# A change to a kernel

A Trainium2 kernel in raw Bass. Each change is traced through the code before it is run; then its result is given, and at the end why.

## The inputs

The reference program's inputs, by name, type and shape:

~~~text
x: float32 [16, 100, 256]
ctx_1024: float32 [16, 361, 256]
g_xattn: float32 [2]
g_ffn: float32 [2]
L0_xattn_Wq: float32 [256, 256]
L0_xattn_bq: float32 [256]
L0_xattn_Wk: float32 [256, 256]
L0_xattn_bk: float32 [256]
L0_xattn_Wv: float32 [256, 256]
L0_xattn_bv: float32 [256]
L0_xattn_Wo: float32 [256, 256]
L0_xattn_bo: float32 [256]
L0_ffn_router_w: float32 [8, 256]
L0_ffn_w1: float32 [8, 1024, 256]
L0_ffn_b1: float32 [8, 1024]
L0_ffn_w2: float32 [8, 256, 1024]
L0_ffn_b2: float32 [8, 256]
L1_xattn_Wqkv: float32 [256, 768]
L1_xattn_bqkv: float32 [768]
L1_xattn_Wqkv_aux: float32 [256, 768]
L1_xattn_bqkv_aux: float32 [768]
L1_xattn_Wo: float32 [256, 256]
L1_xattn_bo: float32 [256]
L1_xattn_g: float32 [16]
L1_ffn_sW1: float32 [1, 256, 1024]
L1_ffn_sb1: float32 [1, 1024]
L1_ffn_sW2: float32 [1, 1024, 256]
L1_ffn_sb2: float32 [1, 256]
L1_ffn_rW1: float32 [15, 256, 512]
L1_ffn_rb1: float32 [15, 512]
L1_ffn_rW2: float32 [15, 512, 256]
L1_ffn_rb2: float32 [15, 256]
L1_ffn_gW: float32 [256, 15]
L1_ffn_gb: float32 [15]
~~~

## The kernel

This version passes the check below. Parts that the changes do not touch are left out, as marked.

~~~python
from contextlib import ExitStack
from dataclasses import dataclass
from typing import Callable
import concourse.bass as bass
from concourse import mybir
F32 = mybir.dt.float32
F16 = mybir.dt.float16
BF16 = mybir.dt.bfloat16
I32 = mybir.dt.int32
U32 = mybir.dt.uint32
ACT = mybir.ActivationFunctionType
ALU = mybir.AluOpType
AX = mybir.AxisListType.X
XY = mybir.AxisListType.XY
P = 128
B, T, D = 16, 100, 256
S = 361
H, DH = 16, 16
KC = D // P
CHUNKS = [(0, 121), (121, 120), (241, 120)]
NJ = len(CHUNKS)
# ... lines 22 to 24 left out
STACK = PARTS * DH
EPS = 1e-5
def on(b):
    return not isinstance(b, int) or 0 <= b < B
def need(eng, sem, value):
    if not isinstance(value, int) or value > 0:
        eng.wait_ge(sem, value)
def heads(ap):
    return ap.rearrange("p (h d) -> p h d", d=DH)
# ... lines 34 to 47 left out
    with nc.Block() as block:
        @block.sync
        def _(sp):
            for stage in stages:
                stage.sync(sp)
        @block.gpsimd
        def _(pool):
            for stage in stages:
                stage.gpsimd(pool)
        @block.vector
        def _(dve):
            for stage in stages:
                stage.vector(dve)
        @block.scalar
        def _(act):
            for stage in stages:
                stage.scalar(act)
        @block.tensor
        def _(pe):
            for stage in stages:
                stage.tensor(pe)
class Pool:
    def __init__(self, nc, ctx, stage):
        self.nc, self.ctx, self.stage = nc, ctx, stage
        self.allocated = []
    def close(self):
        self.nc.clear_and_free_semaphores(self.allocated)
        self.nc.all_engine_barrier()
    def sb(self, name, shape, dt=F32):
        return self.ctx.enter_context(self.nc.sbuf_tensor(f"{self.stage}_{name}", shape, dt))
    def ps(self, name, shape, dt=F32):
        return self.ctx.enter_context(self.nc.psum_tensor(f"{self.stage}_{name}", shape, dt))
    def sem(self, name):
        self.allocated.append(self.nc.alloc_semaphore(f"{self.stage}_{name}"))
        return self.allocated[-1]
    def sems(self, name):
        return [self.sem(f"{name}{i}") for i in range(2)]
class Constants:
    def __init__(self, nc, m, g_xattn, g_ffn):
        self.ident = m.sb("ident", [P, P])
        self.gates = m.sb("gates", [P, 4])
        self.tanhs = m.sb("tanhs", [P, 4])
        self.mhalf = m.sb("mhalf", [P, 1])
        self.zeroed, self.built, self.loaded, self.squashed = (m.sem(n) for n in ("zeroed", "built", "loaded", "squashed"))
        self.g_xattn, self.g_ffn = g_xattn, g_ffn
    def build(self, pool):
        pool.memset(self.ident[:, :], 0.0).then_inc(self.zeroed, 1)
        pool.wait_ge(self.zeroed, 1)
        pool.affine_select(out=self.ident[:, :], in_=self.ident[:, :], compare_op=ALU.not_equal, fill=1.0,
                           base=0, pattern=[[-1, P]], channel_multiplier=1).then_inc(self.built, 1)
        pool.memset(self.mhalf[:, :], -0.5).then_inc(self.built, 1)
        pool.wait_ge(self.built, 2)
    def load(self, sp):
        sp.dma_start(self.gates[:, 0:2], self.g_xattn.partition_broadcast(P)).then_inc(self.loaded, 16)
        sp.dma_start(self.gates[:, 2:4], self.g_ffn.partition_broadcast(P)).then_inc(self.loaded, 16)
    def squash(self, act):
        act.wait_ge(self.loaded, 32)
        act.activation(self.tanhs[:, :], self.gates[:, :], ACT.Tanh).then_inc(self.squashed, 1)
def attend0(nc, m, consts, psum, xs, prep, x_in, ctxT, Wq, bq, Wk, bk, Wv, bv, Wo, bo):
    ident, mhalf, tanhg = consts.ident, consts.mhalf, consts.tanhs[:, 0:1]
    GB, NG = 4, B // 4
    STRIPS, HALVES, PAIRS = 4, 2, 3
    HH = H // HALVES
    HS = H // STRIPS
    NC = 3
    T2, T4 = T // 2, T // 4
    wq, wk, wv = (m.sb(n, [P, KC, D]) for n in ("wq", "wk", "wv"))
    wo = m.sb("wo", [P, KC, D])
    bqs, bks = m.sb("bq", [P, KC]), m.sb("bk", [P, KC])
    bvb, bob = m.sb("bv", [P, D]), m.sb("bo", [P, D])
    own = m.sb("own", [P, 2])
    bqm = m.sb("bqm", [P, KC, 2])
    identb = m.sb("identb", [P, P], BF16)
    stats, mv = m.sb("stats", [T, B, 6]), m.sb("mv", [T, B, 2])
    var, r0, newt, rstd = (m.sb(n, [T, B]) for n in ("var", "r0", "newt", "rstd"))
    ctxt = [m.sb(f"ctx{i}", [P, KC, S]) for i in range(NC)]
    xhat = [m.sb(f"xhat{i}", [T, D]) for i in range(2)]
# ... lines 125 to 131 stand in the diff
    den, rden = m.sb("den", [P, NJ * H]), m.sb("rden", [P, NJ * H])
    negmax = m.sb("negmax", [P, HALVES, HH], BF16)
    oT = m.sb("oT", [P, KC * T])
    ps_s, ps_r = psum[:, 0:2 * PAIRS, :], psum[:, 2 * PAIRS:2 * PAIRS + 2, :]
    x_loaded = [m.sem(f"x_loaded{g}") for g in range(NG)]
    wk_loaded, wq_loaded, wv_loaded, wo_loaded = (m.sem(n) for n in ("wk_loaded", "wq_loaded", "wv_loaded", "wo_loaded"))
    ctx_loaded = [m.sem(f"ctx_loaded{i}") for i in range(NC)]
    cleared, masks_set, scaled = m.sem("cleared"), m.sem("masks_set"), m.sem("scaled")
    moments_step, var_ready, root_ready, newton_step = (m.sem(n) for n in ("moments_step", "var_ready", "root_ready", "newton_step"))
    xhat_ready = m.sem("xhat_ready")
# ... lines 142 to 148 stand in the diff
    x_ready = taken["out"]
    STEPS = range(-1, B + 4)
    ring = [(n, pair_at(t) if off is None else t + off) for t in STEPS for n, off in ORDER
            if (pair_at(t) is not None if off is None else on(t + off))]
    ring_at = {use: i for i, use in enumerate(ring)}
    def ring_bank(name, b):
        return ps_r[:, ring_at[name, b] % 2, :]
    def score_pair(t, j, half):
        p = (2 * (t * NJ + j) + half) % PAIRS
        return ps_s[:, 2 * p:2 * p + 2, :]
    def sync(sp):
        def load_context(b):
            need(sp, ready["value01"], b - NC + 1)
            sp.dma_start(ctxt[b % NC][:, :, :], ctxT[b].rearrange("(c p) s -> p c s", p=P)).then_inc(ctx_loaded[b % NC], 16)
        def load_weights(w, src, bias, bias_src, loaded):
            sp.dma_start(w[:, :, :], src.rearrange("(c p) n -> p c n", p=P)).then_inc(loaded, 16)
            with nc.allow_non_contiguous_dma("one bias a partition"):
                sp.dma_start(bias[:, :], bias_src.rearrange("(c p) -> p c", p=P)).then_inc(loaded, 16)
        def load_x(g):
            sp.dma_start(xs[:, g * GB:(g + 1) * GB, :], x_in[g * GB:(g + 1) * GB].rearrange("b t d -> t b d")).then_inc(x_loaded[g], 16)
        load_x(0)
        load_context(0)
        load_weights(wk, Wk, bks, bk, wk_loaded)
        load_weights(wq, Wq, bqs, bq, wq_loaded)
        sp.dma_start(wv[:, :, :], Wv.rearrange("(c p) n -> p c n", p=P)).then_inc(wv_loaded, 16)
        sp.dma_start(bvb[:, :], bv.partition_broadcast(P)).then_inc(wv_loaded, 16)
        load_context(1)
        sp.dma_start(bob[:, :], bo.partition_broadcast(P)).then_inc(wo_loaded, 16)
        sp.dma_start(wo[:, :, :], Wo.rearrange("(c p) n -> p c n", p=P)).then_inc(wo_loaded, 16)
        consts.load(sp)
        load_context(2)
        for g in range(1, NG):
            load_x(g)
        prep.load(sp)
        for t in range(B + 4):
            if t + NC < B:
                load_context(t + NC)
            p = pair_at(t + 1)
            if p is not None:
                prep.keep(sp, p)
    def gpsimd(pool):
        def root(g):
            at = slice(g * GB, (g + 1) * GB)
            pool.wait_ge(var_ready, g + 1)
            pool.tensor_tensor(r0[:, at], var[:, at], mhalf[0:T, :].to_broadcast([T, GB]), ALU.pow).then_inc(root_ready, 1)
        def halve(t, j):
            r, n = CHUNKS[j][1], t * NJ + j
            p = probs[t % 2][0:r, j]
            pool.wait_ge(exp_done, HALVES * (n + 1))
            need(pool, sum4_done, n)
            pool.tensor_tensor(sum2[0:r, :, :], p[:, :, 0:T2], p[:, :, T2:T], ALU.add).then_inc(sum2_done, 1)
            pool.wait_ge(sum2_done, n + 1)
            need(pool, den_done, n)
            pool.tensor_tensor(sum4[0:r, :, :], sum2[0:r, :, 0:T4], sum2[0:r, :, T4:T2], ALU.add).then_inc(sum4_done, 1)
        def bias_x(b):
            pool.wait_ge(xhat_ready, b + 1)
            pool.wait_ge(scaled, 1)
            pool.tensor_tensor(xs[:, b, :], xs[:, b, :], bob[0:T, :], ALU.add).then_inc(x_biased, 1)
# ... lines 207 to 213 stand in the diff
        for t in range(B + 4):
            if on(t):
                bias_x(t)
                halve(t, 0)
                halve(t, 1)
            p = pair_at(t + 2)
            if p is not None:
                prep.root(pool, p)
            if on(t):
                halve(t, 2)
            if t % GB == 0 and t // GB + 1 < NG:
                root(t // GB + 1)
    def vector(dve):
        def moments(g):
            dve.wait_ge(x_loaded[g], 16)
            for b in range(g * GB, (g + 1) * GB):
                last = dve.bn_stats(stats[:, b, :], xs[:, b, :])
            last.then_inc(moments_step, 1)
            dve.wait_ge(moments_step, 2 * g + 1)
            for b in range(g * GB, (g + 1) * GB):
                last = dve.bn_aggr(mv[:, b, :], stats[:, b, :])
            last.then_inc(moments_step, 1)
            dve.wait_ge(moments_step, 2 * g + 2)
            at = slice(g * GB, (g + 1) * GB)
            dve.tensor_scalar(var[:, at], mv[:, at, 1], EPS, None, ALU.add).then_inc(var_ready, 1)
        def newton(g):
            at = slice(g * GB, (g + 1) * GB)
            dve.wait_ge(var_ready, g + 1)
            dve.wait_ge(root_ready, g + 1)
            dve.tensor_tensor(newt[:, at], r0[:, at], r0[:, at], ALU.mult).then_inc(newton_step, 1)
            dve.wait_ge(newton_step, 4 * g + 1)
            dve.tensor_tensor(newt[:, at], newt[:, at], var[:, at], ALU.mult).then_inc(newton_step, 1)
            dve.wait_ge(newton_step, 4 * g + 2)
            dve.tensor_scalar(newt[:, at], newt[:, at], -0.5, 1.5, ALU.mult, ALU.add).then_inc(newton_step, 1)
            dve.wait_ge(newton_step, 4 * g + 3)
            dve.tensor_tensor(rstd[:, at], r0[:, at], newt[:, at], ALU.mult).then_inc(newton_step, 1)
        def normed(b):
            dve.wait_ge(newton_step, 4 * (b // GB + 1))
            need(dve, ready["xT"], b - 1)
            dve.tensor_scalar(xhat[b % 2][:, :], xs[:, b, :], mv[:, b, 0:1], rstd[:, b:b + 1],
                              ALU.subtract, ALU.mult).then_inc(xhat_ready, 1)
        def maxima(t, j):
            r, n = CHUNKS[j][1], t * NJ + j
            dve.wait_ge(scores_ready, n + 1)
            for half in range(HALVES):
                by_head = score_pair(t, j, half)[0:r, :, 0:HS * T].rearrange("p s (h t) -> p s h t", t=T)
                dve.tensor_reduce(negmax[0:r, half, :].rearrange("p (s h) -> p s h", h=HS), by_head, AX, ALU.max,
                                  negate=True).then_inc(max_done, 1)
        def sums(t, j):
            r, n = CHUNKS[j][1], t * NJ + j
            dve.wait_ge(sum4_done, n + 1)
            need(dve, rden_ready, t)
            dve.tensor_reduce(den[0:r, j * H:(j + 1) * H], sum4[0:r, :, :], AX, ALU.add).then_inc(den_done, 1)
        def scale_v(t):
            dve.wait_ge(den_done, (t + 1) * NJ)
            need(dve, vn_ready, t)
            dve.reciprocal(rden[:, :], den[:, :]).then_inc(rden_ready, 1)
            dve.wait_ge(rden_ready, t + 1)
            dve.wait_ge(taken["value2"], t + 1)
            dve.wait_ge(taken["value01"], t + 1)
# ... lines 274 to 293 stand in the diff
            dve.wait_ge(x_biased, t + 1)
            dve.scalar_tensor_tensor(out=xs[:, t, :], in0=ring_bank("out", t)[0:T, 0:D], scalar=tanhg[0:T, 0:1],
                                     in1=xs[:, t, :], op0=ALU.mult, op1=ALU.add).then_inc(x_ready, 1)
        moments(0)
        dve.wait_ge(consts.built, 2)
        strips = ident[:, :].rearrange("p (r x) -> p r x", x=2 * DH)
        dve.tensor_reduce(own[:, 0:1], strips[:, :, 0:DH], XY, ALU.add)
        dve.tensor_reduce(own[:, 1:2], strips[:, :, DH:2 * DH], XY, ALU.add).then_inc(masks_set, 1)
        dve.tensor_copy(identb[:, :], ident[:, :]).then_inc(masks_set, 1)
        newton(0)
        normed(0)
        dve.wait_ge(masks_set, 2)
        dve.tensor_scalar(own[:, :], own[:, :], DH ** -0.5, None, ALU.mult).then_inc(masks_set, 1)
        dve.wait_ge(masks_set, 3)
        dve.wait_ge(wq_loaded, 32)
# ... lines 309 to 315 stand in the diff
        dve.wait_ge(wo_loaded, 32)
        dve.wait_ge(consts.squashed, 1)
        dve.tensor_scalar(bob[:, :], bob[:, :], tanhg[:, 0:1], None, ALU.mult).then_inc(scaled, 1)
        for t in range(B + 4):
            if on(t - 2):
                residual(t - 2)
# ... lines 322 to 334 stand in the diff
                    if (t + 2) % GB == 0:
                        newton((t + 2) // GB)
                    normed(t + 2)
            p = pair_at(t + 2)
            if p is not None:
                dve.wait_ge(x_ready, 2 * p + 2)
                prep.moments(dve, p)
            p = pair_at(t + 1)
            if p is not None:
# ... lines 344 to 352 stand in the diff
                prep.take_logits(dve, p, ring_bank("logits", p)).then_inc(taken["logits"], 1)
    def scalar(act):
        def take_xT(b):
            act.wait_ge(ready["xT"], b + 1)
            need(act, ready["query"], b - 1)
            act.activation(xT[b % 2][:, :, :], ring_bank("xT", b)[:, 0:KC * T].rearrange("p (c t) -> p c t", c=KC), ACT.Copy).then_inc(taken["xT"], 1)
        def take_k(b, i):
            name = ("key0", "key1")[i]
            act.wait_ge(ready[name], b + 1)
            need(act, scores_ready, NJ * (b - 1))
            act.activation(kT[b % 2][:, i, :], ring_bank(name, b)[:, 0:S], ACT.Identity, bias=bks[:, i:i + 1]).then_inc(taken[name], 1)
        def take_q(b):
            act.wait_ge(ready["query"], b + 1)
            act.wait_ge(masks_set, 4)
            need(act, scores_ready, NJ * (b - 1))
            for i in range(KC):
                for a in range(2):
                    last = act.activation(qz[b % 2][:, i, a, :], ring_bank("query", b)[:, i * T:(i + 1) * T], ACT.Identity,
                                          bias=bqm[:, i, a:a + 1], scale=own[:, a:a + 1])
            last.then_inc(taken["query"], 1)
        def exponents(t, j):
            r, n = CHUNKS[j][1], t * NJ + j
            need(act, ready["sum"], t - 1)
            for half in range(HALVES):
                act.wait_ge(shift_done, n * HALVES + half + 1)
                act.activation(probs[t % 2][0:r, j, half * HH:(half + 1) * HH, :].rearrange("p (s h) t -> p s (h t)", s=2),
                               score_pair(t, j, half)[0:r, :, 0:HS * T], ACT.Exp).then_inc(exp_done, 1)
        def take_o(t):
            act.wait_ge(ready["sum"], t + 1)
            need(act, ready["out"], t)
            act.activation(oT[:, :], ring_bank("sum", t)[:, 0:KC * T], ACT.Copy).then_inc(taken["sum"], 1)
        act.wait_ge(wk_loaded, 32)
        take_xT(0)
        take_k(0, 0)
        take_q(0)
        take_k(0, 1)
        consts.squash(act)
        for t in range(B + 4):
            if on(t + 1):
                take_xT(t + 1)
                take_k(t + 1, 0)
            if on(t):
                exponents(t, 0)
            if on(t + 1):
                take_q(t + 1)
            p = pair_at(t)
            if p is not None:
                act.wait_ge(ready["xturn"], p + 1)
                need(act, ready["logits"], p - 1)
                prep.take_turn(act, p, ring_bank("xturn", p)).then_inc(taken["xturn"], 1)
            if on(t + 1):
                take_k(t + 1, 1)
            if on(t):
                exponents(t, 1)
            if on(t - 1):
                take_o(t - 1)
            if on(t):
                exponents(t, 2)
    def tensor(pe):
        def into(name, b):
            n = ring_at[name, b] - 2
            if n >= 0:
                before, at = ring[n]
                pe.wait_ge(taken[before], at + 1)
            return ring_bank(name, b)
        def transposes(b):
            bank = into("xT", b)
            pe.wait_ge(xhat_ready, b + 1)
            for c in range(KC):
                last = pe.transpose(bank[:, c * T:(c + 1) * T], xhat[b % 2][:, c * P:(c + 1) * P], ident[0:T, 0:T])
            last.then_inc(ready["xT"], 1)
        def project_k(b, i):
            name = ("key0", "key1")[i]
            bank = into(name, b)
            if i == 0:
                pe.wait_ge(ctx_loaded[b % NC], 16 * (b // NC + 1))
            for c in range(KC):
                last = pe.matmul(bank[:, 0:S], wk[:, c, i * P:(i + 1) * P], ctxt[b % NC][:, c, :], start=(c == 0), stop=(c == KC - 1))
            last.then_inc(ready[name], 1)
        def project_q(b):
            bank = into("query", b)
            pe.wait_ge(taken["xT"], b + 1)
            for i in range(KC):
                for c in range(KC):
                    last = pe.matmul(bank[:, i * T:(i + 1) * T], wq[:, c, i * P:(i + 1) * P], xT[b % 2][:, c, :],
                                     start=(c == 0), stop=(c == KC - 1))
            last.then_inc(ready["query"], 1)
        def project_v(b, js):
            name = "value2" if js[0] == 2 else "value01"
            bank = into(name, b)
            for j in js:
                s0, r = CHUNKS[j]
                for c in range(KC):
                    last = pe.matmul(bank[0:r, (j - js[0]) * D:(j - js[0] + 1) * D], ctxt[b % NC][:, c, s0:s0 + r], wv[:, c, :],
                                     start=(c == 0), stop=(c == KC - 1))
            last.then_inc(ready[name], 1)
        def scores(t, j):
            s0, r = CHUNKS[j]
            if t * NJ + j > 0:
                pe.wait_ge(exp_done, HALVES * (t * NJ + j - 1) + 1)
            if j == 0:
                pe.wait_ge(taken["key0"], t + 1)
                pe.wait_ge(taken["key1"], t + 1)
                pe.wait_ge(taken["query"], t + 1)
            for i in range(KC):
                for strip in range(STRIPS):
                    rows = slice(32 * strip, 32 * strip + 32)
                    last = pe.matmul(score_pair(t, j, strip // 2)[0:r, strip % 2, i * 2 * T:(i + 1) * 2 * T], kT[t % 2][rows, i, s0:s0 + r],
                                     qz[t % 2][rows, i, :, :], start=(i == 0), stop=False, skip_group_check=True)
            last.then_inc(scores_ready, 1)
        def shift(t, j, half):
            r, n = CHUNKS[j][1], t * NJ + j
            pe.wait_ge(max_done, n * HALVES + half + 1)
            for s in range(2):
                by_head = negmax[0:r, half, s * HS:(s + 1) * HS].unsqueeze(2).to_broadcast([r, HS, T])
                last = pe.matmul(score_pair(t, j, half)[0:r, s, 0:HS * T], identb[0:r, 0:r], by_head, start=False, stop=True, skip_group_check=True)
            last.then_inc(shift_done, 1)
        def values(t):
            pe.wait_ge(vn_ready, t + 1)
            bank = into("sum", t)
            for g in range(KC):
                for a in range(2):
                    for j, (_, r) in enumerate(CHUNKS):
                        for c in range(CT):
                            h = (g * CT + c) * 2 + a
                            last = pe.matmul(bank[32 * c:32 * c + 32, g * T:(g + 1) * T], vn[0:r, j, h, :], probs[t % 2][0:r, j, h, :],
                                             start=(a == 0 and j == 0), stop=(a == 1 and j == NJ - 1))
            last.then_inc(ready["sum"], 1)
        def project_o(t):
            bank = into("out", t)
            pe.wait_ge(taken["sum"], t + 1)
            for g in range(KC):
                last = pe.matmul(bank[0:T, 0:D], oT[:, g * T:(g + 1) * T], wo[:, g, :], start=(g == 0), stop=(g == KC - 1))
            last.then_inc(ready["out"], 1)
        pe.wait_ge(consts.built, 2)
        pe.wait_ge(wk_loaded, 32)
        pe.wait_ge(wq_loaded, 32)
        transposes(0)
        project_k(0, 0)
        project_q(0)
        pe.wait_ge(wv_loaded, 32)
        project_v(0, (2,))
        project_k(0, 1)
        project_v(0, (0, 1))
        pe.wait_ge(masks_set, 2)
        pe.wait_ge(wo_loaded, 32)
        for t in range(B + 4):
            p = pair_at(t)
            if on(t):
                scores(t, 0)
            if on(t + 1):
                transposes(t + 1)
                project_k(t + 1, 0)
            if on(t):
                shift(t, 0, 0)
            if on(t + 1):
                project_q(t + 1)
            if on(t):
                shift(t, 0, 1)
            if on(t + 1):
                project_v(t + 1, (2,))
            if p is not None:
                prep.turn(pe, p, into("xturn", p)).then_inc(ready["xturn"], 1)
            if on(t):
                scores(t, 1)
            if on(t + 1):
# ... lines 519 to 531 stand in the diff
                bank = into("logits", p)
                pe.wait_ge(taken["xturn"], p + 1)
                prep.logits(pe, p, bank).then_inc(ready["logits"], 1)
            if on(t - 1):
                project_o(t - 1)
            if on(t):
                shift(t, 2, 1)
    def ring_done(pe):
        for name, at in ring[-2:]:
            pe.wait_ge(taken[name], at + 1)
    return Programs(sync, gpsimd, vector, scalar, tensor), taken, ring_done
def attend1(nc, m, consts, psum, xs, prep, ctxT, Wqkv, bqkv, Wqkv_a, bqkv_a, Wo, bo, g):
    ident, mhalf, tanhg = consts.ident, consts.mhalf, consts.tanhs[:, 1:2]
    GB, NG = 4, B // 4
    STRIPS, HALVES, PAIRS = 4, 2, 3
    HH, HS = H // HALVES, H // STRIPS
    NC, NK, NX = 4, 3, 3
    KEYS = T + S
    TILES = [(0, T)] + [(T + s0, r) for s0, r in CHUNKS]
    UNITS = len(TILES)
    w = m.sb("wqkv", [P, KC, 3 * D])
    wa = m.sb("wkv_aux", [P, KC, 2 * D])
    wo = m.sb("wo", [P, KC, D])
    bqk, bka = m.sb("bqk", [P, 2 * KC]), m.sb("bka", [P, KC])
    bvb, bvab, bob = m.sb("bv", [P, D]), m.sb("bv_aux", [P, D]), m.sb("bo", [P, D])
    gate, omgate, gexp = m.sb("gate", [P, H]), m.sb("omgate", [P, H]), m.sb("gexp", [P, H])
    own, bqm, lane = m.sb("own", [P, 2]), m.sb("bqm", [P, KC, 2]), m.sb("lane", [P, HS])
    rowsum = m.sb("rowsum", [P, 2])
    sel = m.sb("sel", [P, 2, P], BF16)
    stats, mv = m.sb("stats", [T, B, 6]), m.sb("mv", [T, B, 2])
    var, r0, newt, rstd = (m.sb(n, [T, B]) for n in ("var", "r0", "newt", "rstd"))
    ctxt = [m.sb(f"ctx{i}", [P, KC, S]) for i in range(NC)]
    xhat = [m.sb(f"xhat{i}", [T, D]) for i in range(2)]
    xT = [m.sb(f"xT{i}", [P, KC, T]) for i in range(NX)]
    qz = [m.sb(f"qz{i}", [P, KC, 2, T]) for i in range(NK)]
    kT = [m.sb(f"kT{i}", [P, KC, KEYS]) for i in range(NK)]
    vm = [m.sb(f"vm{i}", [T, H, 32]) for i in range(2)]
    va = [m.sb(f"va{i}", [P, NJ, H, 32]) for i in range(2)]
    negmax = [m.sb(f"negmax{i}", [T, P]) for i in range(2)]
    shift = m.sb("shift", [P, HS, T], BF16)
    probs = [m.sb(f"probs{i}", [P, UNITS, H, T]) for i in range(2)]
    osb = [[m.sb(f"o{n}{i}", [P, HG * T]) for i in range(2)] for n in "ma"]
    rden = m.sb("rden", [T, 2, H])
    mixed = [m.sb(f"mixed{i}", [T, D]) for i in range(2)]
    mix, mixT = m.sb("mix", [T, D]), m.sb("mixT", [P, KC, T])
    ps_s, ps_r = psum[:, 0:2 * PAIRS, :], psum[:, 2 * PAIRS:2 * PAIRS + 2, :]
    ctx_loaded = [m.sem(f"ctx_loaded{i}") for i in range(NC)]
    w_loaded, wa_loaded, rest_loaded = (m.sem(n) for n in ("w_loaded", "wa_loaded", "rest_loaded"))
    masks_set, filled, gexp_ready, scaled, bo_scaled = (m.sem(n) for n in ("masks_set", "filled", "gexp_ready", "scaled", "bo_scaled"))
    moments_step, var_ready, root_ready, newton_step = (m.sem(n) for n in ("moments_step", "var_ready", "root_ready", "newton_step"))
    xhat_ready, x_biased = m.sem("xhat_ready"), m.sem("x_biased")
    by_query_ready, max_done, by_key_ready, exp_done = (m.sem(n) for n in ("by_query_ready", "max_done", "by_key_ready", "exp_done"))
    rden_ready, mixed_ready, mix_ready = m.sem("rden_ready"), m.sem("mixed_ready"), m.sem("mix_ready")
    ORDER = (("max", 0), ("key0", 2), ("key1", 2), ("sum_main", -1), ("turn_main", -2), ("xT", 2), ("sum_aux", -1),
             ("own", 2), ("turn_aux", -2), ("value01", 0), ("mixT", -2), ("xturn", None), ("value2", 0), ("out", -2),
             ("logits", None), ("value_own", 0))
    ready = {n: m.sem(f"{n}_ready") for n, _ in ORDER}
    taken = {n: m.sem(f"{n}_taken") for n, _ in ORDER}
    x_ready = taken["out"]
    STEPS = range(-2, B + 4)
    ring = [(n, pair_at(t) if off is None else t + off) for t in STEPS for n, off in ORDER
            if (pair_at(t) is not None if off is None else on(t + off))]
    ring_at = {use: i for i, use in enumerate(ring)}
    score_uses = [use for t in range(-1, B) for u in range(UNITS) for use in (("q", t + 1, u), ("k", t, u)) if on(use[1])]
    score_at = {use: i for i, use in enumerate(score_uses)}
    def ring_bank(name, b):
        return ps_r[:, ring_at[name, b] % 2, :]
    def score_pair(kind, b, u, half):
        p = (2 * score_at[kind, b, u] + half) % PAIRS
        return ps_s[:, 2 * p:2 * p + 2, :]
    def sync(sp):
        def load_context(b):
            need(sp, ready["value2"], b - NC + 1)
            sp.dma_start(ctxt[b % NC][:, :, :], ctxT[b].rearrange("(c p) s -> p c s", p=P)).then_inc(ctx_loaded[b % NC], 16)
        load_context(0)
        w_rows, wa_rows = (a.rearrange("(c p) n -> p c n", p=P) for a in (Wqkv, Wqkv_a))
        sp.dma_start(wa[:, :, 0:D], wa_rows[:, :, D:2 * D]).then_inc(wa_loaded, 16)
        sp.dma_start(w[:, :, 0:2 * D], w_rows[:, :, 0:2 * D]).then_inc(w_loaded, 16)
# ... lines 610 to 613 left out
        for tile, src in ((gexp, g), (bvb, bqkv[2 * D:3 * D]), (bvab, bqkv_a[2 * D:3 * D]), (bob, bo)):
# ... lines 615 to 627 left out
    def gpsimd(pool):
# ... lines 629 to 637 left out
        for i in range(2):
            pool.memset(negmax[i][:, :], 0.0).then_inc(filled, 1)
            pool.memset(vm[i][:, :, DH:32], 0.0).then_inc(filled, 1)
            pool.memset(va[i][:, :, :, DH:32], 0.0).then_inc(filled, 1)
        pool.wait_ge(filled, 6)
        for i in range(2):
            pool.memset(vm[i][:, :, DH:DH + 1], 1.0).then_inc(filled, 1)
            pool.memset(va[i][:, :, :, DH:DH + 1], 1.0).then_inc(filled, 1)
# ... lines 646 to 657 left out
    def vector(dve):
# ... lines 659 to 680 left out
        def normed(b):
            dve.wait_ge(newton_step, 4 * (b // GB + 1))
            need(dve, ready["xT"], b - 1)
            dve.tensor_scalar(xhat[b % 2][:, :], xs[:, b, :], mv[:, b, 0:1], rstd[:, b:b + 1],
                              ALU.subtract, ALU.mult).then_inc(xhat_ready, 1)
        def maxima(b, u):
            dve.wait_ge(by_query_ready, b * UNITS + u + 1)
            if u == 0:
                need(dve, ready["max"], b - 1)
            for half in range(HALVES):
                pair = score_pair("q", b, u, half)
                by_strip = negmax[b % 2][:, :].rearrange("p (s x) -> p s x", s=STRIPS)[:, 2 * half:2 * half + 2, :]
                dve.tensor_reduce(by_strip[:, :, u], pair[0:T, :, 0:T], AX, ALU.max, negate=True)
                dve.tensor_reduce(by_strip[:, :, HS + u], pair[0:T, :, T:KEYS], AX, ALU.max, negate=True).then_inc(max_done, 1)
        def take_max(b):
            dve.wait_ge(ready["max"], b + 1)
            need(dve, by_key_ready, b * UNITS)
            bank = ring_bank("max", b)
            dve.tensor_tensor(shift[:, :, :], bank[:, 0:T].unsqueeze(1).to_broadcast([P, HS, T]),
                              lane[:, :].unsqueeze(2).to_broadcast([P, HS, T]), ALU.mult).then_inc(taken["max"], 1)
        def take_values01(b):
            dve.wait_ge(ready["value01"], b + 1)
            need(dve, ready["sum_aux"], b - 1)
            bank = ring_bank("value01", b)
            for j in (0, 1):
                r = CHUNKS[j][1]
                last = dve.tensor_tensor(va[b % 2][0:r, j, :, 0:DH], heads(bank[0:r, j * D:(j + 1) * D]), heads(bvab[0:r, :]), ALU.add)
            last.then_inc(taken["value01"], 1)
        def take_value2(b):
            dve.wait_ge(ready["value2"], b + 1)
            r = CHUNKS[2][1]
            dve.tensor_tensor(va[b % 2][0:r, 2, :, 0:DH], heads(ring_bank("value2", b)[0:r, 0:D]), heads(bvab[0:r, :]),
                              ALU.add).then_inc(taken["value2"], 1)
        def take_value_own(b):
            dve.wait_ge(ready["value_own"], b + 1)
            need(dve, ready["sum_main"], b - 1)
            dve.tensor_tensor(vm[b % 2][:, :, 0:DH], heads(ring_bank("value_own", b)[0:T, 0:D]), heads(bvb[0:T, :]),
                              ALU.add).then_inc(taken["value_own"], 1)
        def normalize(b, i):
# ... lines 720 to 722 left out
            by_head = ring_bank(name, b)[0:T, :].rearrange("p (h e) -> p h e", e=32)
            dve.reciprocal(rden[:, i, :], by_head[:, :, DH]).then_inc(rden_ready, 1)
            dve.wait_ge(rden_ready, 2 * b + i + 1)
            dve.tensor_tensor(heads(mixed[i][:, :]), by_head[:, :, 0:DH], rden[:, i, :].unsqueeze(2).to_broadcast([T, H, DH]),
# ... lines 727 to 732 left out
        def residual(b):
            dve.wait_ge(ready["out"], b + 1)
            dve.wait_ge(x_biased, b + 1)
            dve.scalar_tensor_tensor(out=xs[:, b, :], in0=ring_bank("out", b)[0:T, 0:D], scalar=tanhg[0:T, 0:1],
                                     in1=xs[:, b, :], op0=ALU.mult, op1=ALU.add).then_inc(x_ready, 1)
        def set_masks():
            strips = ident[:, :].rearrange("p (r x) -> p r x", x=32)
            dve.tensor_reduce(own[:, 0:1], strips[:, :, 0:DH], XY, ALU.add)
            dve.tensor_reduce(own[:, 1:2], strips[:, :, DH:32], XY, ALU.add)
# ... lines 742 to 745 left out
            dve.tensor_scalar(own[:, :], own[:, :], DH ** -0.5, None, ALU.mult).then_inc(masks_set, 1)
# ... lines 747 to 751 left out
        def scale_rest():
# ... lines 753 to 760 left out
            by_gate = gate[:, :].unsqueeze(2).to_broadcast([P, H, DH])
            by_omgate = omgate[:, :].unsqueeze(2).to_broadcast([P, H, DH])
# ... lines 763 to 766 left out
            dve.tensor_tensor(heads(bvb[:, :]), heads(bvb[:, :]), by_omgate, ALU.mult).then_inc(scaled, 1)
# ... lines 768 to 775 left out
        for t in STEPS:
# ... lines 777 to 781 left out
            if on(t + 1):
                maxima(t + 1, 0)
            if on(t + 1):
                maxima(t + 1, 1)
            if on(t - 2):
                normalize(t - 2, 0)
            if on(t + 1):
                maxima(t + 1, 2)
# ... lines 790 to 801 left out
            if on(t + 1):
                maxima(t + 1, 3)
# ... lines 804 to 808 left out
            if p is not None:
                dve.wait_ge(ready["logits"], p + 1)
                prep.take_logits(dve, p, ring_bank("logits", p)).then_inc(taken["logits"], 1)
# ... lines 812 to 819 left out
    def scalar(act):
        def take_key(b, i):
            name = ("key0", "key1")[i]
            act.wait_ge(ready[name], b + 1)
            need(act, by_key_ready, (b - NK + 1) * UNITS)
            act.activation(kT[b % NK][:, i, T:KEYS], ring_bank(name, b)[:, 0:S], ACT.Identity, bias=bka[:, i:i + 1]).then_inc(taken[name], 1)
        def take_xT(b):
            act.wait_ge(ready["xT"], b + 1)
            need(act, ready["value_own"], b - NX + 1)
            act.activation(xT[b % NX][:, :, :], ring_bank("xT", b)[:, 0:KC * T].rearrange("p (c t) -> p c t", c=KC),
                           ACT.Copy).then_inc(taken["xT"], 1)
        def take_own(b):
# ... lines 832 to 834 left out
            bank = ring_bank("own", b)
# ... lines 836 to 849 left out
        def take_sum(b, i):
# ... lines 851 to 853 left out
            act.activation(osb[i][b % 2][:, :], ring_bank(name, b)[:, 0:HG * T], ACT.Copy).then_inc(taken[name], 1)
        def take_mixT(b):
            act.wait_ge(ready["mixT"], b + 1)
            need(act, ready["out"], b)
            act.activation(mixT[:, :, :], ring_bank("mixT", b)[:, 0:KC * T].rearrange("p (c t) -> p c t", c=KC), ACT.Copy).then_inc(taken["mixT"], 1)
        act.wait_ge(wa_loaded, 32)
        act.wait_ge(w_loaded, 32)
        for t in STEPS:
# ... lines 862 to 887 left out
            if p is not None:
                act.wait_ge(ready["xturn"], p + 1)
                prep.take_turn(act, p, ring_bank("xturn", p)).then_inc(taken["xturn"], 1)
# ... lines 891 to 897 left out
    def tensor(pe):
        def into(name, b):
# ... lines 900 to 903 left out
            return ring_bank(name, b)
# ... lines 905 to 914 left out
        def project_key(b, i):
            name = ("key0", "key1")[i]
# ... lines 917 to 922 left out
        def turn_x(b):
            bank = into("xT", b)
# ... lines 925 to 927 left out
            last.then_inc(ready["xT"], 1)
        def project_own(b):
            bank = into("own", b)
            pe.wait_ge(taken["xT"], b + 1)
            for i in range(2 * KC):
                for c in range(KC):
                    last = pe.matmul(bank[:, i * T:(i + 1) * T], w[:, c, i * P:(i + 1) * P], xT[b % NX][:, c, :], start=(c == 0), stop=(c == KC - 1))
            last.then_inc(ready["own"], 1)
        def by_query(b, u):
            scores_free("q", b, u)
            if u == 0:
                pe.wait_ge(taken["own"], b + 1)
                pe.wait_ge(taken["key1"], b + 1)
# ... lines 941 to 946 left out
        def by_key(b, u):
# ... lines 948 to 956 left out
            for strip in range(STRIPS):
                rows = slice(32 * strip, 32 * strip + 32)
                last = pe.matmul(score_pair("k", b, u, strip // 2)[0:r, strip % 2, 0:HS * T], sel[rows, min(u, 1), 0:r],
                                 shift[rows, :, :], start=False, stop=True, skip_group_check=True)
# ... lines 961 to 987 left out
        def values01(b):
            bank = into("value01", b)
# ... lines 990 to 993 left out
            last.then_inc(ready["value01"], 1)
        def values2(b):
            bank = into("value2", b)
            s0, r = CHUNKS[2]
            value(bank, 0, r, lambda c: ctxt[b % NC][:, c, s0:s0 + r], lambda c: wa[:, c, D:2 * D]).then_inc(ready["value2"], 1)
        def values_own(b):
            bank = into("value_own", b)
            value(bank, 0, T, lambda c: xT[b % NX][:, c, :], lambda c: w[:, c, 2 * D:3 * D]).then_inc(ready["value_own"], 1)
# ... lines 1002 to 1012 left out
        for t in STEPS:
# ... lines 1014 to 1054 left out
            if p is not None:
                prep.turn(pe, p, into("xturn", p)).then_inc(ready["xturn"], 1)
# ... lines 1057 to 1061 left out
            if p is not None:
                bank = into("logits", p)
                pe.wait_ge(taken["xturn"], p + 1)
# ... lines 1065 to 1097 left out
def experts(nc, m, consts, psum, xs, name, x_out, router, router_b, pack1, pack2, b2, top, ff, shared):
# ... lines 1099 to 1105 left out
    FC = ff // P
# ... lines 1107 to 1123 left out
    before = m.sb("before", [P, E, E])
# ... lines 1125 to 1243 left out
    def main(m, taken, ring_done):
# ... lines 1245 to 1270 left out
        xT, hT = slots("xT", [P, KC, P]), slots("hT", [P, FC, P])
# ... lines 1272 to 1305 left out
        def shared_hidden(pe, g, fs):
            pe.wait_ge(sw_loaded, 64)
            pe.wait_ge(taken["xturn"], (g + 1) * GB // 2)
# ... lines 1309 to 1384 left out
        def vector(dve):
# ... lines 1386 to 1474 left out
            def take_xT(t):
                dve.wait_ge(xT_ready, t + 1)
                need(dve, h_ready, (t - N + 1) * U)
                dve.tensor_copy(xT[t % N][:, :, :], ps_t[:, 0, 0:D].rearrange("p (c t) -> p c t", c=KC)).then_inc(xT_taken, 1)
# ... lines 1479 to 1541 left out
        def tensor(pe):
# ... lines 1543 to 1548 left out
            def hidden(t):
                pe.wait_ge(w1_in[t % N], (t // N + 1) * 16)
                pe.wait_ge(xT_taken, t + 1)
                for u in range(U):
                    need(pe, h_taken, t * U + u - N + 1)
                    for i in range(UNIT):
                        f = (u * UNIT + i) * P
                        for c in range(KC):
                            last = pe.matmul(ps_h[:, (t * U + u) % N, i * P:(i + 1) * P], w1[t % N][:, c * ff + f:c * ff + f + P],
                                             xT[t % N][:, c, :], start=(c == 0), stop=(c == KC - 1))
# ... lines 1559 to 1647 left out
def by_strip(w):
    lead = w.shape[:-1]
    n = len(lead)
    return w.reshape(*lead, 4, KC, 2, DH).transpose(*range(n), n + 1, n, n + 2, n + 3).reshape(*lead, D)
# ... lines 1652 to 1677 left out
~~~

## The check

Each version is built for the chip and then run in the instruction-level simulator with its race detector on. The run must end, and the outputs must be finite and agree with the reference within bounds. A version can fail by a data race, a semaphore race, a deadlock, NaN or inf, wrong values, a read of memory that it has not written, or a refusal by the build. The simulator fills memory that was never written with NaN and refuses most reads of bytes that still belong to an earlier tile.

## Change 1, to the kernel above

~~~diff
--- before.py
+++ after.py
@@ -125,7 +125,7 @@
     xT = [m.sb(f"xT{i}", [P, KC, T]) for i in range(2)]
     qz = [m.sb(f"qz{i}", [P, KC, 2, T]) for i in range(2)]
     kT = [m.sb(f"kT{i}", [P, KC, S]) for i in range(2)]
-    v = [m.sb(f"v{i}", [P, NJ, D]) for i in range(2)]
+    v = [m.sb(f"v{i}", [P, NJ, D]) for i in range(3)]
     vn = m.sb("vn", [P, NJ, H, 32])
     probs = [m.sb(f"probs{i}", [P, NJ, H, T]) for i in range(2)]
     sum2, sum4 = m.sb("sum2", [P, H, T2]), m.sb("sum4", [P, H, T4])
@@ -142,7 +142,7 @@
     scores_ready, max_done, shift_done, exp_done = (m.sem(n) for n in ("scores_ready", "max_done", "shift_done", "exp_done"))
     sum2_done, sum4_done, den_done, rden_ready, vn_ready = (m.sem(n) for n in ("sum2_done", "sum4_done", "den_done", "rden_ready", "vn_ready"))
     x_biased = m.sem("x_biased")
-    ORDER = (("xT", 1), ("key0", 1), ("query", 1), ("value2", 1), ("xturn", None), ("key1", 1), ("sum", -1), ("value01", 1),
+    ORDER = (("xT", 1), ("key0", 1), ("query", 1), ("value2", 1), ("xturn", None), ("key1", 1), ("value01", 1), ("sum", -1),
              ("logits", None), ("out", -1))
     ready = {n: m.sem(f"{n}_ready") for n, _ in ORDER}
     taken = {n: m.sem(f"{n}_taken") for n, _ in ORDER}
@@ -207,7 +207,7 @@
         consts.build(pool)
         root(0)
         pool.memset(den[:, :], 1.0).then_inc(cleared, 1)
-        for i in range(2):
+        for i in range(3):
             pool.memset(v[i][:, :, :], 0.0).then_inc(cleared, 1)
         pool.memset(vn[:, :, :, :], 0.0).then_inc(cleared, 1)
         prep.fill(pool)
@@ -274,20 +274,20 @@
             need(dve, ready["sum"], t)
             by_pair = vn[:, :, :, :].rearrange("p j (n a) (e d) -> p (j n) (a e) d", a=2, d=DH)
             dve.tensor_tensor(by_pair[:, :, 0:4:3, :],
-                              v[t % 2][:, :, :].rearrange("p j (n a d) -> p (j n) a d", a=2, d=DH),
+                              v[t % 3][:, :, :].rearrange("p j (n a d) -> p (j n) a d", a=2, d=DH),
                               rden[:, :].rearrange("p (n a) -> p n a", a=2).unsqueeze(3).to_broadcast([P, NJ * H // 2, 2, DH]),
                               ALU.mult).then_inc(vn_ready, 1)
         def take_v2(b):
             r = CHUNKS[2][1]
             dve.wait_ge(ready["value2"], b + 1)
-            need(dve, vn_ready, b - 1)
-            dve.tensor_tensor(v[b % 2][0:r, 2, :], ring_bank("value2", b)[0:r, 0:D], bvb[0:r, :], ALU.add).then_inc(taken["value2"], 1)
+            need(dve, vn_ready, b - 2)
+            dve.tensor_tensor(v[b % 3][0:r, 2, :], ring_bank("value2", b)[0:r, 0:D], bvb[0:r, :], ALU.add).then_inc(taken["value2"], 1)
         def take_v01(b):
             dve.wait_ge(ready["value01"], b + 1)
-            need(dve, vn_ready, b - 1)
+            need(dve, vn_ready, b - 2)
             for j in (0, 1):
                 r = CHUNKS[j][1]
-                last = dve.tensor_tensor(v[b % 2][0:r, j, :], ring_bank("value01", b)[0:r, j * D:(j + 1) * D], bvb[0:r, :], ALU.add)
+                last = dve.tensor_tensor(v[b % 3][0:r, j, :], ring_bank("value01", b)[0:r, j * D:(j + 1) * D], bvb[0:r, :], ALU.add)
             last.then_inc(taken["value01"], 1)
         def residual(t):
             dve.wait_ge(ready["out"], t + 1)
@@ -309,7 +309,7 @@
         dve.tensor_tensor(bqm[:, :, :], bqs[:, :].unsqueeze(2).to_broadcast([P, KC, 2]),
                           own[:, :].unsqueeze(1).to_broadcast([P, KC, 2]), ALU.mult).then_inc(masks_set, 1)
         normed(1)
-        dve.wait_ge(cleared, 4)
+        dve.wait_ge(cleared, 5)
         dve.wait_ge(wv_loaded, 32)
         take_v2(0)
         take_v01(0)
@@ -322,13 +322,17 @@
             if on(t):
                 maxima(t, 0)
             if on(t - 1):
+                sums(t - 1, 1)
+            if on(t + 1):
+                take_v2(t + 1)
+            if on(t):
+                maxima(t, 1)
+            if on(t - 1):
                 sums(t - 1, 2)
                 scale_v(t - 1)
             if on(t + 1):
-                take_v2(t + 1)
-            if on(t):
-                maxima(t, 1)
-                sums(t, 0)
+                take_v01(t + 1)
+            if on(t):
                 if t % GB == 0 and t // GB + 1 < NG:
                     moments(t // GB + 1)
                 if t + 2 < B:
@@ -344,9 +348,7 @@
                 prep.normed(dve, p)
             if on(t):
                 maxima(t, 2)
-                sums(t, 1)
-            if on(t + 1):
-                take_v01(t + 1)
+                sums(t, 0)
             p = pair_at(t)
             if p is not None:
                 dve.wait_ge(ready["logits"], p + 1)
@@ -519,13 +521,13 @@
                 project_k(t + 1, 1)
             if on(t):
                 shift(t, 1, 0)
+            if on(t + 1):
+                project_v(t + 1, (0, 1))
+            if on(t):
+                shift(t, 1, 1)
+                scores(t, 2)
             if on(t - 1):
                 values(t - 1)
-            if on(t):
-                shift(t, 1, 1)
-                scores(t, 2)
-            if on(t + 1):
-                project_v(t + 1, (0, 1))
             if on(t):
                 shift(t, 2, 0)
             if p is not None:
~~~

### Trace

**1. The diff, hunk by hunk.**
- `v` grows from 2 to 3 buffers of [128, 3, 256] F32, +3072 bytes a partition.
- `ORDER`: `("value01", 1)` moves ahead of `("sum", -1)`, so PSUM ring parity and the `into` predecessors change.
- Pool clears `v[0..2]`, so `cleared` ends at 5.
- `scale_v` reads `v[t % 3]`. `take_v2` and `take_v01` write `v[b % 3]` behind `need(dve, vn_ready, b - 2)`.
- The prologue waits `cleared` 5.
- DVE step t: `sums(t-1,1)`, `take_v2(t+1)`, `maxima(t,1)`, `sums(t-1,2)`, `scale_v(t-1)`, `take_v01(t+1)`, then the norm work.
- The tail of the DVE step is `maxima(t,2)`, `sums(t,0)`, logits.
- PE: `project_v(t+1,(0,1))` goes between `shift(t,1,0)` and `shift(t,1,1)`; `values(t-1)` follows `scores(t,2)`.

**2. Clearing and space.** The increments of `cleared` are den 1, v 3, vn 1, which is 5, and `dve.wait_ge(cleared, 5)` precedes `take_v2(0)`. The unused rows of `v[2]` (120 to 127) are thus zero before `scale_v(2)` reads all 128. Printed attend0 buffers come to roughly 90 KiB; prep's are left out, so the total cannot be formed, but the growth is 3 KiB.

**3. Does a write to v overtake a reader?** At t=0, b=1 writes `v[1]`; at t=1, b=2 writes `v[2]`, both never read yet. At t=2, b=3 writes `v[0]`, with `vn_ready` >= 1, meaning `scale_v(0)` has completed; it is issued at t=1. Middle, t=8: b=9 writes `v[0]`, last held by batch 6, and `vn_ready` >= 7 covers `scale_v(6)`, issued at t=7. Last, t=14: b=15 writes `v[0]`, old batch 12, wait 13. Meanwhile `scale_v(t-1)` reads `v[(t-1)%3]`, a different slot from t+1. The distance b-2 is exact for three slots.

**4. Are the v values there for `scale_v(t-1)`?** It waits `taken["value2"]` >= t and `taken["value01"]` >= t. Batch t-1 was taken in step t-2 or the prologue. `taken["value2"]` may already count t+1, but all its increments come from DVE, a strict FIFO, so reaching t still means take t-1 finished.

**5. Does the ring order match the PE issue order?** Ring for step t: xT, key0, query, value2, [xturn], key1, value01, sum, [logits], out. PE issues transposes, key0, query, value2, turn, key1, value01, values, logits, project_o. The prologue issues xT, key0, query, value2, key1, value01 of batch 0, matching t=-1. Both agree, so waiting on `ring[n-2]` guards exactly the previous use of the same bank. New predecessors:
- sum(t-1) waits key1(t+1);
- logits waits value01(t+1);
- out(t-1) waits value01(t+1), or sum(t-1) when logits is present;
- xT of the next step waits sum or logits.

For the bank collision the skill's PSUM page describes, each taker increments `taken` on its own reading instruction, and that precedes the next write to the bank.

**6. Can PE and DVE wait on each other in a middle step?** Take t=8.
- PE `scores(8,1)` needs the first half of `exponents(8,0)`, hence `shift(8,0,0)`, issued earlier.
- key1(9) without xturn needs `take_q(9)`; with xturn it needs `take_v2(9)`. DVE reaches that after `maxima(8,0)` and `sums(7,1)`.
- `sums(7,1)` needs `halve(7,1)`, whose second add needs `den_done` 22, which is `sums(7,0)` at the end of DVE step 7.
- `maxima(8,1)` needs `scores(8,1)`, issued before.
- `sums(7,2)` needs `halve(7,2)`, whose second add needs `den_done` 23 from `sums(7,1)`, just issued.
- `scale_v(7)` needs `ready["sum"]` 7, which is `values(6)`, in PE step 7.
- `take_v01(9)` needs `project_v(9,(0,1))`, which PE issues before `values(7)`.
- PE `values(7)` needs `vn_ready` 8 and `taken["key1"]` for 9. `scores(8,2)` ahead of it needs `exponents(8,1)` half 0, which needs `ready["sum"]` >= 7 only.

Every edge points backwards.

**7. Does Pool, now held longer, close a cycle?** Pool runs `halve(t,1)` before `prep.root(pair_at(t+2))`; the second add of `halve(t,1)` needs `sums(t,0)` at the end of DVE step t. That root serves `prep.normed` in DVE step t+1, which is later. Could group roots stall? `root(1)` follows `halve(0,2)`, which needs `sums(0,1)` in DVE step 1; `newton(1)` stands at step 2. Likewise `root(2)` is released by `sums(4,1)` in step 5, and `newton(2)` is at step 6. `bias_x(t)` follows `halve(t-1,2)`, released early in DVE step t; `residual(t)` is at t+2. One step of margin remains.

**8. den, sum4 and vn.** Sums still run with n ascending: (7,1), (7,2), then (8,0). `sums(8,0)` needs `rden_ready` >= 8, which the reciprocal of `scale_v(7)` gives, so den columns 0 to 15 are not overwritten before they are read. `sums(7,1)` and `sums(7,2)` precede that reciprocal, and `den_done` 24 is waited on. sum4 is rewritten only after `need(pool, den_done, n)`. vn is rewritten only after `need(dve, ready["sum"], t)`.

**9. probs, negmax, ctxt.** `exponents(8, j)` overwrites `probs[0]` after `ready["sum"]` 7, so `values(6)` is done. That waited `vn_ready` 7, hence every halve of batch 6. `maxima(t,2)` overwrites negmax after `scores_ready`. Since `scores(t,2)` is still issued after `shift(t,1,1)`, and the skill's TensorE page has matmuls completing in program order, the shift's reads are over. `load_context` waits `ready["value01"]`; value01 is still the last ctxt reader of a batch, after key1.

**10. ACT and the end.** `take_o(t-1)` sits after `exponents(t,1)`, whose shifts precede `values(t-1)` on PE. `exponents(t,2)` follows `take_o`, but nothing before `values(t-1)` needs it. At t=15 no t+1 work exists; `sums(14,1)`, `sums(14,2)` and `scale_v(14)` run, and `sums(15,0)` follows in the tail of the step. At t=16, `sums(15,1)`, `sums(15,2)`, `scale_v(15)` and `values(15)` run. The residual of 15 is at t=17. `ring_done` takes the last two ring entries, which still have takers.

**11. Weighing.** No printed line leaves an unordered access or a circular wait. The `pair_at` body and prep's internals are left out, but their place in the order changes relative to the sums, followed in step 7, and on DVE relative to `take_v01(t+1)`, which now stands ahead of `prep.normed`. The riskiest new access is `take_v2(t+1)` writing v before `scale_v(t-1)` has read its own batch; `need(dve, vn_ready, b - 2)` with `v[b % 3]` closes it. The forecast is that the version passes.

Verdict before the run: it passes the check (chance of passing: 91 in 100).

### Result

The version passed the check.

## Why change 1 passed

A near version deadlocked:

~~~text
DeadlockException: Deadlock detected!
simulate(): machine quiescent with 51 timeline(s) still parked — deadlock:
  core 0 I-1163: parked on SemWait { wait: SyncWait { sync_type: semaphore, id: 138, ant_name: Some("at0_den_done"), wait_mode: sem_ge_imm, wait_value: Some(3), wait_reg: None }, receive_overhead_ns: 35 }
  core 0 I-1846: parked on SemWait { wait: SyncWait { sync_type: semaphore, id: 140, ant_name: Some("at0_vn_ready"), wait_mode: sem_ge_imm, wait_value: Some(1), wait_reg: None }, receive_overhead_ns: 7 }
[cut]
~~~

From that version to this one (the hunks that bear on the fault; 2 others are left out):

~~~diff
--- before.py
+++ after.py
@@ -126,5 +126,5 @@
     qz = [m.sb(f"qz{i}", [P, KC, 2, T]) for i in range(2)]
     kT = [m.sb(f"kT{i}", [P, KC, S]) for i in range(2)]
-    v = [m.sb(f"v{i}", [P, NJ, D]) for i in range(2)]
+    v = [m.sb(f"v{i}", [P, NJ, D]) for i in range(3)]
     vn = m.sb("vn", [P, NJ, H, 32])
     probs = [m.sb(f"probs{i}", [P, NJ, H, T]) for i in range(2)]
@@ -275,5 +275,5 @@
             by_pair = vn[:, :, :, :].rearrange("p j (n a) (e d) -> p (j n) (a e) d", a=2, d=DH)
             dve.tensor_tensor(by_pair[:, :, 0:4:3, :],
-                              v[t % 2][:, :, :].rearrange("p j (n a d) -> p (j n) a d", a=2, d=DH),
+                              v[t % 3][:, :, :].rearrange("p j (n a d) -> p (j n) a d", a=2, d=DH),
                               rden[:, :].rearrange("p (n a) -> p n a", a=2).unsqueeze(3).to_broadcast([P, NJ * H // 2, 2, DH]),
                               ALU.mult).then_inc(vn_ready, 1)
@@ -281,12 +281,12 @@
             r = CHUNKS[2][1]
             dve.wait_ge(ready["value2"], b + 1)
-            need(dve, vn_ready, b - 1)
-            dve.tensor_tensor(v[b % 2][0:r, 2, :], ring_bank("value2", b)[0:r, 0:D], bvb[0:r, :], ALU.add).then_inc(taken["value2"], 1)
+            need(dve, vn_ready, b - 2)
+            dve.tensor_tensor(v[b % 3][0:r, 2, :], ring_bank("value2", b)[0:r, 0:D], bvb[0:r, :], ALU.add).then_inc(taken["value2"], 1)
         def take_v01(b):
             dve.wait_ge(ready["value01"], b + 1)
-            need(dve, vn_ready, b - 1)
+            need(dve, vn_ready, b - 2)
             for j in (0, 1):
                 r = CHUNKS[j][1]
-                last = dve.tensor_tensor(v[b % 2][0:r, j, :], ring_bank("value01", b)[0:r, j * D:(j + 1) * D], bvb[0:r, :], ALU.add)
+                last = dve.tensor_tensor(v[b % 3][0:r, j, :], ring_bank("value01", b)[0:r, j * D:(j + 1) * D], bvb[0:r, :], ALU.add)
             last.then_inc(taken["value01"], 1)
         def residual(t):
~~~

The easiest place to break is DVE step t, where `take_v2(t + 1)` is issued before `scale_v(t - 1)`. With two slots, batch t+1 reuses the slot of batch t-1, so `need(dve, vn_ready, b - 1)` asks for the `vn_ready` increment of `scale_v(t - 1)`. That instruction stands later on the same in-order queue.

First trip, t=1: `take_v2(2)` waits for `vn_ready` 1, which only `scale_v(0)` gives. The near version stopped there. The message shows a wait on `at0_vn_ready` for 1. PE's `values(0)` waits for the same value, but it stands behind `shift(1, 1, 0)`, which needs `maxima(1, 1)`, and that stands behind the stuck take; so the first wait for this value is the take's. The wait on `at0_den_done` for 3 is likely Pool's `halve(1, 0)`, starved because `sums(0, 2)` stands behind the stuck take.

In the passing version, `need(dve, vn_ready, b - 2)` with `v[b % 3]` makes batch 2 wait for nothing and batch 3 wait for `scale_v(0)`, issued one step earlier. The slot written is never the one `scale_v(t - 1)` still has to read. Slot count, index and wait must move together. The rule comes from the code and from the skill's in-order Vector queue; the message agrees.

The trace in hindsight. The forecast was right. Step 3 decided it: b=3 waits 1, b=9 waits 7, b=15 waits 13, each recounted and each given by a `scale_v` issued one step before the take. Step 6's values (`den_done` 22 and 23, `ready["sum"]` 7) and the predecessors listed in step 5 recount correctly. Step 5's list leaves out value01(t+1), which now waits for value2(t+1), or for xturn when it is present; both are issued earlier. Step 6's "only" is too strong: `exponents(8,1)` half 0 also waits for `shift(8,1,0)`, issued before `scores(8,2)`. Step 2's unused rows 120 to 127 hold for chunks 1 and 2; chunk 0 has 121 rows, so there they are 121 to 127. None of these changes the outcome.

Step 4's "may already count t+1" is true if it means batch t+1, but loose as a value: `take_v2(t + 1)` is issued before `scale_v(t - 1)`, so `taken["value2"]` can stand at t+2. Its conclusion holds.

Steps 2, 5, 6 and 7 rested partly on left-out lines (prep's buffers and internals, `pair_at`). The pass settles the doubts on space and on a circular wait in the simulator. A chip run is not run.

To carry over. When a producer is moved ahead of the consumer on the same in-order queue, check that its slot-free wait is met by an instruction already issued. If it is not, check that buffer count, every modulo index and the wait's offset all grow together.
